# A change to a kernel

A Trainium2 kernel in raw Bass. Each change is traced through the code before it is run; then its result is given, and at the end why.

## The inputs

The reference program's inputs, by name, type and shape:

~~~text
x: float32 [8, 256, 512]
ctx_2048: float32 [8, 256, 512]
L0_attn_Wq: float32 [512, 512]
L0_attn_Wk: float32 [512, 128]
L0_attn_Wv: float32 [512, 128]
L0_attn_Wo: float32 [512, 512]
L0_xattn_Wq: float32 [512, 512]
L0_xattn_bq: float32 [512]
L0_xattn_Wk: float32 [512, 512]
L0_xattn_bk: float32 [512]
L0_xattn_Wv: float32 [512, 512]
L0_xattn_bv: float32 [512]
L0_xattn_Wo: float32 [512, 512]
L0_xattn_bo: float32 [512]
L0_ffn_gate_weight: float32 [64, 512]
L0_ffn_inv_mapping: int32 [8, 8]
L0_ffn_mask_up_W: float32 [8, 512, 8]
L0_ffn_gate_W: float32 [8, 352, 512]
L0_ffn_gate_qa: float32 [8, 8, 8, 512]
L0_ffn_gate_qb: float32 [8, 8, 352, 8]
L0_ffn_gate_scale: float32 [8, 352]
L0_ffn_up_W: float32 [8, 352, 512]
L0_ffn_up_qa: float32 [8, 8, 8, 512]
L0_ffn_up_qb: float32 [8, 8, 352, 8]
L0_ffn_up_scale: float32 [8, 352]
L0_ffn_down_W: float32 [8, 512, 352]
L0_ffn_down_qa: float32 [8, 8, 8, 352]
L0_ffn_down_qb: float32 [8, 8, 512, 8]
L0_ffn_down_scale: float32 [8, 512]
L0_ffn_sh_gate_W: float32 [704, 512]
L0_ffn_sh_up_W: float32 [704, 512]
L0_ffn_sh_down_W: float32 [512, 704]
~~~

## The kernel

This version passes the check below. Parts that the changes do not touch are left out, as marked.

~~~python
from contextlib import ExitStack
import concourse.bass as bass
from concourse import mybir
ALU = mybir.AluOpType
ACT = mybir.ActivationFunctionType
F32, F32R = mybir.dt.float32, mybir.dt.float32r
AX_X = mybir.AxisListType.X
P = 128
B, S, D = 8, 256, 512
T = B * S
NT = T // P
KC = D // P
TB = 512
NB = T // TB
F, K8, R8, I = 8, 8, 8, 352
# ... lines 16 to 24 left out
KV, G, HD = 4, 4, 32
NEG = -1e30
NH = KV * G
# ... lines 28 to 36 left out
        body(b, False, False)
    body(B - 1, False, True)
class Steps:
    def __init__(self, eng, sem, per, turn):
        self.eng, self.sem, self.per, self.turn, self.n = eng, sem, per, turn, 0
    def did(self, instruction):
        instruction.then_inc(self.sem, 1)
        self.n += 1
    def settle(self):
        self.eng.wait_ge(self.sem, self.turn * self.per + self.n)
    def close(self):
        assert self.n == self.per, self.n
def alone(eng, past):
    eng.sem_inc(past, 1)
class Splitter:
    def __init__(self, nc, ctx):
        self.nc = nc
        self.landed = [ctx.enter_context(nc.semaphore(f"weights_landed{n}")) for n in range(4)]
        self.loads = [0] * 4
        self.high, self.low = ctx.enter_context(nc.semaphore("split_high")), ctx.enter_context(nc.semaphore("split_low"))
        self.done = 0
    def split(self, loads, sync=None, gpsimd=None):
        nc, before = self.nc, self.done
        with ExitStack() as ctx:
            raws = [ctx.enter_context(nc.sbuf_tensor(f"land_{hi.tensor.name}", list(hi.shape), F32)) for _, hi, _ in loads]
            block = ctx.enter_context(nc.Block())
            for n in range(len(loads)):
                self.loads[n] += 1
            @block.sync
            def _(sp):
                for n, (src, _, _) in enumerate(loads):
                    sp.dma_start(raws[n][:], src).then_inc(self.landed[n], 16)
                if sync:
                    sync(sp)
            if gpsimd:
                block.gpsimd(gpsimd)
            @block.scalar
            def _(act):
                for n, (_, hi, _) in enumerate(loads):
                    act.wait_ge(self.landed[n], 16 * self.loads[n])
                    nc.scalar.activation(hi, raws[n][:], ACT.Copy).then_inc(self.high, 1)
            @block.vector
            def _(dve):
                for n, (_, hi, lo) in enumerate(loads):
                    dve.wait_ge(self.high, before + n + 1)
                    nc.vector.tensor_tensor(lo, raws[n][:], hi.bitcast(F32), ALU.subtract).then_inc(self.low, 1)
                dve.wait_ge(self.low, before + len(loads))
            self.done += len(loads)
def attention(nc, splitter, A, ident, bo, x2T, xtok):
    with ExitStack() as ctx:
        def sb(name, shape, dt=F32):
            return ctx.enter_context(nc.sbuf_tensor(name, shape, dt))
        def sem(name):
            return ctx.enter_context(nc.semaphore(name))
        WQH, WQL = sb("WQH", [P, KC, D], F32R), sb("WQL", [P, KC, D], F32R)
        WKH, WKL = sb("WKH", [P, KC, P], F32R), sb("WKL", [P, KC, P], F32R)
        WOH, WOL = sb("WOH", [P, G, D], F32R), sb("WOL", [P, G, D], F32R)
        wv = sb("wv_sb", [P, KC, P])
        identR = sb("identR", [P, P], F32R)
        mask_f = sb("mask_f", [P, KV, P + S])
        mask0, mask1 = sb("mask0", [P, KV, P], F32R), sb("mask1", [P, 2, S], F32R)
        xT, x_in = sb("xT_raw", [P, KC, S]), sb("x_raw", [P, 2, D])
        XH, XL = sb("aXH", [P, KC, S], F32R), sb("aXL", [P, KC, S], F32R)
        QH, QL = sb("QH", [P, G, S], F32R), sb("QL", [P, G, S], F32R)
        KH, KL = sb("KH", [P, KV, S], F32R), sb("KL", [P, KV, S], F32R)
        V = sb("V", [P, 2, P])
        p0, p1 = sb("p0", [P, 2, KV, P]), sb("p1", [P, 2, KV, S])
        PT = sb("PT", [P, 2, KV, 3 * P])
        OH, OL = sb("OH", [P, G, S], F32R), sb("OL", [P, G, S], F32R)
        nm, sums, rinv = (sb(n, [P, 2, 8]) for n in ("nm", "sums", "rinv"))
        xs = sb("xs", [P, 2, D])
        st, mv, ve, rstd, half = sb("st", [P, 2, 6]), sb("mv", [P, 2, 2]), sb("ve", [P, 2]), sb("rstd", [P, 2]), sb("half", [P, 2])
        s_ps = [ctx.enter_context(nc.psum_tensor(f"s_ps{i}", [P, 512], F32)) for i in range(3)]
        t_ps = [ctx.enter_context(nc.psum_tensor(f"t_ps{i}", [P, 4, P], F32)) for i in range(3)]
        j_ps = [ctx.enter_context(nc.psum_tensor(f"j_ps{i}", [P, 512], F32)) for i in range(2)]
        l_w, l_x, l_xt = sem("l_w"), sem("l_x"), sem("l_xt")
        consts, const_r, past = sem("consts"), sem("const_r"), sem("past")
        xh_rdy, xl_rdy = sem("a_xh"), sem("a_xl")
        proj_done, hi_rdy, lo_rdy, v_rdy = sem("proj_done"), sem("hi_rdy"), sem("lo_rdy"), sem("v_rdy")
        s_done, max_rdy, exp_done, rinv_rdy, norm_rdy = (sem(n) for n in ("s_done", "max_rdy", "exp_done", "rinv_rdy", "norm_rdy"))
# ... lines 117 to 123 stand in the diff
        def first_loads(sp):
            sp.dma_start(xT[:], A["xT"][:, :, 0:S]).then_inc(l_xt, 16)
            sp.dma_start(x_in[:], A["x"][0:S, :].rearrange("(i p) n -> p i n", p=P)).then_inc(l_x, 16)
            sp.dma_start(wv[:], A["wv"]).then_inc(l_w, 16)
            sp.dma_start(bo[:], A["xbo"].partition_broadcast(P)).then_inc(l_w, 16)
        def constants(pool):
            nc.gpsimd.memset(mask_f[:], 0.0).then_inc(consts, 1)
            nc.gpsimd.memset(half[:], -0.5).then_inc(consts, 1)
            nc.gpsimd.memset(KH[:].bitcast(F32), 0.0).then_inc(consts, 1)
            nc.gpsimd.memset(KL[:].bitcast(F32), 0.0).then_inc(consts, 1)
            pool.wait_ge(consts, 1)
            nc.gpsimd.affine_select(out=mask_f[:, :, 0:P], in_=mask_f[:, :, 0:P], compare_op=ALU.is_ge, fill=NEG,
                                    base=0, pattern=[[0, KV], [-1, P]], channel_multiplier=1).then_inc(consts, 1)
            nc.gpsimd.affine_select(out=mask_f[:, 0:2, P:P + S], in_=mask_f[:, 0:2, P:P + S], compare_op=ALU.is_ge, fill=NEG,
                                    base=P, pattern=[[0, 2], [-1, S]], channel_multiplier=1).then_inc(consts, 1)
        splitter.split([(A["wk"], WKH[:], WKL[:]), (A["wq"], WQH[:], WQL[:]), (A["wo"], WOH[:], WOL[:])], first_loads, constants)
        block = ctx.enter_context(nc.Block())
        @block.sync
        def _(sp):
            def batch(b, first, last):
                if not last:
                    sp.wait_ge(proj_done, NPJ * (b + 1))
                    alone(sp, past)
                    sp.dma_start(xT[:], A["xT"][:, :, bass.ds((b + 1) * S, S)]).then_inc(l_xt, 16)
                    sp.wait_ge(r_rdy, 2 * (b + 1))
                    alone(sp, past)
                    sp.dma_start(x_in[:], A["x"][bass.ds((b + 1) * S, S), :].rearrange("(i p) n -> p i n", p=P)).then_inc(l_x, 16)
            over_batches(sp, batch)
        @block.gpsimd
        def _(pool):
            pool.wait_ge(l_w, 32)
            def rows_out(b):
                for i in range(2):
                    pool.wait_ge(xs_rdy, 2 * b + i + 1)
                    alone(pool, past)
                    nc.gpsimd.tensor_tensor(xtok[:, bass.ds(2 * b + i, 1), :], xs[:, i:i + 1, :], bo[:].unsqueeze(1),
                                            ALU.add).then_inc(xtok_rdy, 1)
            def batch(b, first, last):
                for g in range(G):
                    u = g % 2
                    pool.wait_ge(rinv_rdy, G * b + g + 1)
                    nc.gpsimd.tensor_tensor(p0[:, u], p0[:, u], rinv[:, u, 0:4].unsqueeze(2).to_broadcast([P, KV, P]), ALU.mult)
                    nc.gpsimd.tensor_tensor(p1[:, u], p1[:, u], rinv[:, u, 4:8].unsqueeze(2).to_broadcast([P, KV, S]),
                                            ALU.mult).then_inc(norm_rdy, 1)
                    if g == 1 and not first:
                        rows_out(b - 1)
                for i in range(2):
                    pool.wait_ge(ve_rdy, 2 * b + i + 1)
                    nc.gpsimd.tensor_tensor(rstd[:, i:i + 1], ve[:, i:i + 1], half[:, i:i + 1], ALU.pow).then_inc(rstd_rdy, 1)
                if last:
                    rows_out(b)
            over_batches(pool, batch)
        @block.scalar
        def _(act):
            copy = lambda out, src: nc.scalar.activation(out, src, ACT.Copy)
            def split_x(b):
                act.wait_ge(l_xt, 16 * (b + 1))
                after(act, proj_done, NPJ * b)
                copy(XH[:], xT[:]).then_inc(xh_rdy, 1)
            def k_high(b):
                act.wait_ge(proj_done, NPJ * b + 1)
                after(act, s_done, U * G * b)
                for kv in range(KV):
                    rows = slice(HD * kv, HD * kv + HD)
                    done = copy(KH[rows, kv, :], s_ps[0][rows, 0:S])
                done.then_inc(hi_rdy, 1)
            def q_high(b, g):
                act.wait_ge(proj_done, NPJ * b + g + 2)
                nc.scalar.activation(QH[:, g, :], s_ps[(g + 1) % 3][:, 0:S], ACT.Copy, scale=SCALE).then_inc(hi_rdy, 1)
            def v_copy(b):
                act.wait_ge(proj_done, NPJ * b + NPJ)
                copy(V[:].rearrange("p i v -> p (i v)"), j_ps[0][:, 0:S]).then_inc(v_rdy, 1)
            def exps(b, g):
                u = g % 2
                for unit, kvs in enumerate(((0, 1, 2, 3), (0, 1), (2, 3))):
                    act.wait_ge(max_rdy, U * (G * b + g) + unit + 1)
                    for kv in kvs:
                        n = kv if unit == 0 else 4 + kv
                        probs, keys = (p0, P) if unit == 0 else (p1, S)
                        at = (kv - kvs[0]) * keys
                        done = nc.scalar.activation(probs[:, u, kv, :], s_ps[unit][:, at:at + keys], ACT.Exp,
                                                    bias=nm[:, u, n:n + 1], accum_out=sums[:, u, n:n + 1])
                    done.then_inc(exp_done, 1)
            def pt_copy(b, g):
                act.wait_ge(t_done, G * b + g + 1)
                copy(PT[:, g % 2, :, 0:P], t_ps[0][:])
                copy(PT[:, g % 2, :, 2 * P:3 * P], t_ps[2][:]).then_inc(pt_act, 1)
            def o_copy(b, g):
                act.wait_ge(o_done, G * b + g + 1)
                copy(OH[:, g, :], j_ps[g % 2][:, 0:S]).then_inc(oh_rdy, 1)
            def features_out(b):
                for i in range(2):
                    act.wait_ge(xt_done, 2 * b + i + 1)
                    alone(act, past)
                    copy(x2T[:, 0:2, bass.ds(b * S + i * P, P)], t_ps[i][:, 0:2, :]).then_inc(xt_act, 1)
            act.wait_ge(consts, 6)
            copy(mask0[:], mask_f[:, :, 0:P]).then_inc(const_r, 1)
            copy(mask1[:], mask_f[:, 0:2, P:P + S]).then_inc(const_r, 1)
            copy(identR[:], ident[:]).then_inc(const_r, 1)
            split_x(0)
            k_high(0)
            for g in range(G):
# ... lines 226 to 257 left out
        def _(dve):
# ... lines 259 to 262 left out
            def k_low(b):
                dve.wait_ge(hi_rdy, (G + 1) * b + 1)
                for kv in range(KV):
                    rows = slice(HD * kv, HD * kv + HD)
                    done = sub(KL[rows, kv, :], s_ps[0][rows, 0:S], KH[rows, kv, :].bitcast(F32))
                done.then_inc(lo_rdy, 1)
            def q_low(b, g):
                dve.wait_ge(hi_rdy, (G + 1) * b + g + 2)
                nc.vector.scalar_tensor_tensor(QL[:, g, :], s_ps[(g + 1) % 3][:, 0:S], SCALE, QH[:, g, :].bitcast(F32),
                                               ALU.mult, ALU.subtract).then_inc(lo_rdy, 1)
            def maximum(b, g, unit):
                u = g % 2
                at, heads = ((0, 4), (4, 2), (6, 2))[unit]
                dve.wait_ge(s_done, U * (G * b + g) + unit + 1)
                nc.vector.tensor_reduce(nm[:, u, at:at + heads], s_ps[unit][:].rearrange("p (v s) -> p v s", v=heads), AX_X,
                                        ALU.max, negate=True).then_inc(max_rdy, 1)
            def reciprocals(b, g):
                u = g % 2
                dve.wait_ge(exp_done, U * (G * b + g + 1))
                nc.vector.reciprocal(rinv[:, u, :], sums[:, u, :]).then_inc(rinv_rdy, 1)
            def pt_copy(b, g):
                dve.wait_ge(t_done, G * b + g + 1)
                nc.vector.tensor_copy(PT[:, g % 2, :, P:2 * P], t_ps[1][:]).then_inc(pt_dve, 1)
            def o_low(b, g):
                dve.wait_ge(oh_rdy, G * b + g + 1)
# ... lines 288 to 293 left out
            def features_out(b):
                for i in range(2):
                    dve.wait_ge(xt_act, 2 * b + i + 1)
                    alone(dve, past)
# ... lines 298 to 300 left out
            for g in range(G):
                q_low(0, g)
            def batch(b, first, last):
                own = Steps(dve, dve_steps, 2 * 2, b)
                def maxima(g):
                    for unit in range(U):
                        maximum(b, g, unit)
                maximum(b, 0, 0)
                if not first:
                    norm_out(b - 1)
                maximum(b, 0, 1)
                maximum(b, 0, 2)
                if not first:
                    features_out(b - 1)
                reciprocals(b, 0)
                maxima(1)
                reciprocals(b, 1)
                pt_copy(b, 0)
                maxima(2)
                if not last:
                    split_x(b + 1)
                reciprocals(b, 2)
                o_low(b, 0)
                pt_copy(b, 1)
                maxima(3)
                reciprocals(b, 3)
                o_low(b, 1)
                pt_copy(b, 2)
                if not last:
                    k_low(b + 1)
                o_low(b, 2)
                if not last:
                    q_low(b + 1, 0)
                    q_low(b + 1, 1)
                pt_copy(b, 3)
                if not last:
                    q_low(b + 1, 2)
                    q_low(b + 1, 3)
                o_low(b, 3)
                dve.wait_ge(l_x, 16 * (b + 1))
                after(dve, xtok_rdy, 2 * b)
                for i in range(2):
                    dve.wait_ge(wo_done, 2 * b + i + 1)
                    nc.vector.tensor_tensor(xs[:, i, :], j_ps[i][:], x_in[:, i, :], ALU.add).then_inc(r_rdy, 1)
                    dve.wait_ge(r_rdy, 2 * b + i + 1)
                    own.did(nc.vector.bn_stats(st[:, i, :], xs[:, i, :]))
                    own.settle()
                    alone(dve, past)
                    own.did(nc.vector.bn_aggr(mv[:, i, :], st[:, i, :]))
                    own.settle()
                    nc.vector.tensor_scalar(ve[:, i:i + 1], mv[:, i, 1:2], EPS, None, ALU.add).then_inc(ve_rdy, 1)
                own.close()
                if last:
                    norm_out(b)
                    features_out(b)
            over_batches(dve, batch)
        @block.tensor
        def _(pe):
            mm = nc.tensor.matmul
            def three(out, wh, wl, xh, xl, first, last):
                mm(out, wh, xh, start=first, stop=False)
                mm(out, wh, xl, start=False, stop=False)
                return mm(out, wl, xh, start=False, stop=last)
            def keys(b):
                pe.wait_ge(xl_rdy, b + 1)
                after(pe, exp_done, U * (G * b - 1) + 1 if not isinstance(b, int) or b else 0)
                for k in range(KC):
                    done = three(s_ps[0][:, 0:S], WKH[:, k, :], WKL[:, k, :], XH[:, k, :], XL[:, k, :], k == 0, k == KC - 1)
                done.then_inc(proj_done, 1)
            def queries(b, g):
                if g < 2:
                    after(pe, exp_done, U * (G * b - 1) + g + 2 if not isinstance(b, int) or b else 0)
                else:
                    pe.wait_ge(lo_rdy, (G + 1) * b + g - 1)
                for k in range(KC):
                    c = slice(g * P, (g + 1) * P)
                    done = three(s_ps[(g + 1) % 3][:, 0:S], WQH[:, k, c], WQL[:, k, c], XH[:, k, :], XL[:, k, :], k == 0, k == KC - 1)
                done.then_inc(proj_done, 1)
            def vals(b):
                after(pe, r_rdy, 2 * b - 1)
                for i in range(2):
                    for k in range(KC):
                        done = mm(j_ps[0][:, i * P:(i + 1) * P], xT[:, k, i * P:(i + 1) * P], wv[:, k, :],
# ... lines 384 to 399 stand in the diff
                after(pe, pt_act, G * b + g)
                after(pe, pt_dve, G * b + g)
                if g == 0:
                    after(pe, xt_dve, 2 * b)
                for kv in range(KV):
                    nc.tensor.transpose(t_ps[0][:, kv, :], p0[:, u, kv, :], ident[:])
                    nc.tensor.transpose(t_ps[1][:, kv, :], p1[:, u, kv, 0:P], ident[:])
                    done = nc.tensor.transpose(t_ps[2][:, kv, :], p1[:, u, kv, P:S], ident[:])
                done.then_inc(t_done, 1)
            def values(b, g):
                u = g % 2
                pe.wait_ge(pt_act, G * b + g + 1)
                pe.wait_ge(pt_dve, G * b + g + 1)
                if g == 0:
                    pe.wait_ge(v_rdy, b + 1)
                if g < 2:
                    after(pe, r_rdy, 2 * b)
                else:
                    pe.wait_ge(ol_rdy, G * b + g - 1)
                for kv in range(KV):
                    mm(j_ps[g % 2][HD * kv:HD * kv + HD, 0:S], V[:, 0, HD * kv:HD * kv + HD], PT[:, u, kv, 0:S],
                       start=True, stop=False)
                for kv in range(KV):
                    done = mm(j_ps[g % 2][HD * kv:HD * kv + HD, P:S], V[:, 1, HD * kv:HD * kv + HD], PT[:, u, kv, S:S + P],
                              start=False, stop=True)
                done.then_inc(o_done, 1)
            def outputs(b):
                for i in range(2):
                    for g in range(G):
                        t = slice(i * P, (i + 1) * P)
                        if i == 0:
                            pe.wait_ge(ol_rdy, G * b + g + 1)
                        done = three(j_ps[i][:], OH[:, g, t], OL[:, g, t], WOH[:, g, :], WOL[:, g, :], g == 0, g == G - 1)
                    done.then_inc(wo_done, 1)
            def turn_rows(b):
                pe.wait_ge(pt_act, G * (b + 1))
                pe.wait_ge(pt_dve, G * (b + 1))
                for i in range(2):
                    pe.wait_ge(xs_rdy, 2 * b + i + 1)
                    for c in range(KC):
                        done = nc.tensor.transpose(t_ps[i][:, c, :], xs[:, i, c * P:(c + 1) * P], ident[:])
                    done.then_inc(xt_done, 1)
            pe.wait_ge(l_w, 32)
            pe.wait_ge(const_r, 3)
            keys(0)
            for g in range(G):
                queries(0, g)
            def batch(b, first, last):
                scores(b, 0)
                if not first:
                    turn_rows(b - 1)
                scores(b, 1)
                vals(b)
                turn(b, 0)
                scores(b, 2)
                values(b, 0)
                turn(b, 1)
                scores(b, 3)
                values(b, 1)
                turn(b, 2)
                if last:
                    values(b, 2)
                    turn(b, 3)
                    values(b, 3)
                else:
                    keys(b + 1)
                    values(b, 2)
                    queries(b + 1, 0)
                    queries(b + 1, 1)
                    turn(b, 3)
                    queries(b + 1, 2)
                    queries(b + 1, 3)
                    values(b, 3)
                outputs(b)
                if last:
                    turn_rows(b)
            over_batches(pe, batch)
def cross(nc, splitter, A, ident, x2T, xtok):
    with ExitStack() as ctx:
        def sb(name, shape, dt=F32):
            return ctx.enter_context(nc.sbuf_tensor(name, shape, dt))
        def sem(name):
            return ctx.enter_context(nc.semaphore(name))
# ... lines 483 to 487 left out
        apart_f, apart, identR = sb("apart_f", [P, 8, 2, NH]), sb("apart", [P, 8, 2, NH], F32R), sb("xidentR", [P, P], F32R)
        PB = sb("pb", [P, 32, 4, 2 * NH])
        l_c, l_b, consts, const_r = sem("l_c"), sem("l_b"), sem("x_consts"), sem("x_const_r")
# ... lines 491 to 511 left out
        VR, VT = sb("vr", [P, 2, NH, HD]), sb("xVT", [P, 32, HD])
        pr = sb("pr", [P, 4, 8, 32])
        top, sums, rinv = (sb("x" + n, [P, 4, 8]) for n in ("top", "sums", "rinv"))
# ... lines 515 to 520 left out
        past = sem("x_past")
        ch_rdy, cl_rdy, xh_rdy, xl_rdy = sem("x_ch"), sem("x_cl"), sem("x_xh"), sem("x_xl")
        proj_done, kt_rdy, vr_rdy, qt_rdy = sem("x_proj"), sem("x_kt"), sem("x_vr"), sem("x_qt")
        kb_rdy, vb_rdy, qb_rdy = sem("x_kb"), sem("x_vb"), sem("x_qb")
        s_done, max_rdy, sub_rdy, exp_done, sum_rdy, rinv_rdy, norm_rdy = (
            sem("x_" + n) for n in ("s_done", "max_rdy", "sub_rdy", "exp_done", "sum_rdy", "rinv_rdy", "norm_rdy"))
        vt_rdy, pb_rdy, o_done, oh_rdy, ol_rdy = (sem("x_" + n) for n in ("vt_rdy", "pb_rdy", "o_done", "oh_rdy", "ol_rdy"))
        wo_done, r_rdy, ve_rdy, rstd_rdy, xs_rdy, xt_done, xt_rdy, xtok_rdy = (
            sem("x_" + n) for n in ("wo_done", "r_rdy", "ve_rdy", "rstd_rdy", "xs_rdy", "xt_done", "xt_rdy", "xtok_rdy"))
        dve_steps = sem("x_dve_steps")
# ... lines 531 to 541 left out
        def _(sp):
            def context(b):
                sp.wait_ge(cl_rdy, b)
                alone(sp, past)
# ... lines 546 to 551 left out
        def _(pool):
# ... lines 553 to 562 left out
            def divide(b, w):
                pool.wait_ge(rinv_rdy, 2 * b + w + 1)
                part = slice(2 * w, 2 * w + 2)
# ... lines 566 to 570 left out
            def rows_out(b, i):
                pool.wait_ge(xs_rdy, 2 * b + i + 1)
                alone(pool, past)
# ... lines 574 to 605 left out
        def _(act):
# ... lines 607 to 611 left out
            def x_high(b):
                after(act, proj_done, NPJ * b)
                if not isinstance(b, int):
                    alone(act, past)
# ... lines 616 to 620 left out
            def exps(b, w):
                act.wait_ge(sub_rdy, 2 * b + w + 1)
                nc.scalar.activation(pr[:, 2 * w:2 * w + 2], pr[:, 2 * w:2 * w + 2], ACT.Exp).then_inc(exp_done, 1)
# ... lines 624 to 628 left out
            def features_out(b, i):
                act.wait_ge(xt_done, 2 * b + i + 1)
                alone(act, past)
# ... lines 632 to 634 left out
            copy(identR[:], ident[:]).then_inc(const_r, 1)
# ... lines 636 to 661 left out
        def _(dve):
# ... lines 663 to 666 left out
            def x_low(b):
                dve.wait_ge(xh_rdy, b + 1)
                if not isinstance(b, int):
                    alone(dve, past)
                sub(XL[:], x2T[:, :, bass.ds(b * S, S)], XH[:].bitcast(F32)).then_inc(xl_rdy, 1)
            def keys_turned(b, s):
                dve.wait_ge(proj_done, NPJ * b + s + 1)
                after(dve, s_done, b)
                nc.vector.transpose(TK[:, s], j_ps[s][:].rearrange("p (h d) -> p h d", h=NH)).then_inc(kt_rdy, 1)
            def queries_turned(b, s):
                dve.wait_ge(proj_done, NPJ * b + 4 + s + 1)
                after(dve, s_done, b)
# ... lines 679 to 683 left out
            def less_maxima(b, w):
                part = slice(2 * w, 2 * w + 2)
                dve.wait_ge(s_done, b + 1)
# ... lines 687 to 689 left out
            def reciprocals(b, w):
                part = slice(2 * w, 2 * w + 2)
                dve.wait_ge(exp_done, 2 * b + w + 1)
# ... lines 693 to 695 left out
            def probs_turned(b, w):
                dve.wait_ge(norm_rdy, 2 * b + w + 1)
                for g in range(4):
                    rows = slice(32 * g, 32 * g + 32)
                    done = nc.vector.transpose(PB[rows, 16 * w:16 * w + 16, g, :],
                                               pr[rows, 2 * w:2 * w + 2].rearrange("p k m h -> p (k m) h"))
# ... lines 702 to 707 left out
            def residual(b, i, own):
# ... lines 709 to 716 left out
                alone(dve, past)
# ... lines 718 to 733 left out
            def batch(b, first, last):
                own = Steps(dve, dve_steps, 4, b)
# ... lines 736 to 766 left out
        def _(pe):
            mm = nc.tensor.matmul
            def three(out, wh, wl, xh, xl, first, last):
                mm(out, wh, xh, start=first, stop=False)
                mm(out, wh, xl, start=False, stop=False)
                return mm(out, wl, xh, start=False, stop=last)
            def project(b, n):
# ... lines 774 to 780 left out
                elif n == 2:
                    after(pe, qt_rdy, 2 * b)
                elif n < 5:
# ... lines 784 to 788 left out
                t = slice(s * P, (s + 1) * P)
                for k in range(KC):
                    done = three(j_ps[n % 3][:], xh[:, k, t], xl[:, k, t], WH[w][:, k, :], WL[w][:, k, :], k == 0, k == KC - 1)
                done.then_inc(proj_done, 1)
            def scores(b):
                after(pe, sub_rdy, 2 * b)
                for k in range(4):
                    mm(so_ps[:, k, 0:S], identR[:], apart[:].rearrange("p m u h -> p (m u h)"), start=True, stop=False,
                       skip_group_check=True)
                pe.wait_ge(kb_rdy, 2 * (b + 1))
                pe.wait_ge(qb_rdy, 2 * (b + 1))
                alone(pe, past)
                for m in range(8):
                    for n in range(4):
                        for g in range(4):
                            k, rows = (n + g) % 4, slice(32 * g, 32 * g + 32)
                            done = mm(so_ps[rows, k, 32 * m:32 * m + 32], TQ[rows, :, :, 8 * k + m].rearrange("p s h -> p (s h)"),
                                      TK[rows, :, :, 8 * k + m].rearrange("p s h -> p (s h)"), start=False, stop=True,
                                      skip_group_check=True)
                done.then_inc(s_done, 1)
            def values(b):
# ... lines 810 to 812 left out
                alone(pe, past)
                for k in range(4):
                    for m in range(8):
                        t = 8 * k + m
                        for j in range(4):
                            out = so_ps[32 * j:32 * j + 32, k, S:2 * S].rearrange("p (x m) -> p x m", m=8)[:, :, m]
                            probs = PB[:, t].rearrange("p g (x j) -> p x g j", j=4)[:, :, :, j]
                            done = mm(out, VT[:, t, :], probs, start=True, stop=True, skip_group_check=True)
                done.then_inc(o_done, 1)
            def outputs(b, i, projected):
# ... lines 823 to 827 left out
                for k in range(KC):
                    done = three(j_ps[i][:], OH[:, i, k, :], OL[:, i, k, :], WOH[:, k, :], WOL[:, k, :], k == 0, k == KC - 1)
# ... lines 830 to 859 left out
class Landing:
    def __init__(self, nc, ctx, A):
        self.nc, self.A = nc, A
        self.gu = [ctx.enter_context(nc.sbuf_tensor(f"gu_raw{j}", [P, KC, 2, M], F32)) for j, M in enumerate(ITILES)]
# ... lines 864 to 867 left out
        at, M = KC * 2 * P * j, ITILES[j]
# ... lines 869 to 878 left out
def experts(nc, A, landing, ident, x2T, xtok, scal, soft_f, soft_hl):
    F32, F32R = mybir.dt.float32, mybir.dt.float32r
    with ExitStack() as ctx:
        def sb(name, shape, dt=F32):
            return ctx.enter_context(nc.sbuf_tensor(name, shape, dt))
        def sem(name):
            return ctx.enter_context(nc.semaphore(name))
        MUS = sb("MUS", [72, D], F32R)
        QAH, QAL = sb("QAH", [P, KC, P], F32R), sb("QAL", [P, KC, P], F32R)
        GUH = [sb(f"GUH{j}", [P, KC, 2, M], F32R) for j, M in enumerate(ITILES)]
        GUL = [sb(f"GUL{j}", [P, KC, 2, M], F32R) for j, M in enumerate(ITILES)]
# ... lines 890 to 905 left out
        with ExitStack() as router:
            def rt(name, shape, dt=F32):
                return router.enter_context(nc.sbuf_tensor(name, shape, dt))
# ... lines 909 to 927 left out
        l_mu, l_qa, l_qb, l_qd, l_db = (sem(n) for n in ("l_mu", "l_qa", "l_qb", "l_qd", "l_db"))
        l_wrep, l_ws = [sem(f"l_wrep{b}") for b in range(2)], [sem(f"l_ws{b}") for b in range(2)]
        qb_scaled, db_scaled = sem("qb_scaled"), sem("db_scaled")
        gu_hi, dw_hi, lr_hi = sem("gu_hi"), sem("dw_hi"), sem("lr_hi")
        w_gu, w_dw, w_mu, w_qa, w_qb, w_qd, w_db = (sem(n) for n in ("w_gu", "w_dw", "w_mu", "w_qa", "w_qb", "w_qd", "w_db"))
        pool_consts = sem("pool_consts")
        xe_done, qa_done, gu_done, qd_done, y_done = (sem(n) for n in ("xe_done", "qa_done", "gu_done", "qd_done", "y_done"))
        xe_rdy, xh_rdy, xl_rdy = sem("xe_rdy"), sem("xh_rdy"), sem("xl_rdy")
        low_rdy, gu2_hi, gu2_rdy, d_hi, d_rdy = (sem(n) for n in ("low_rdy", "gu2_hi", "gu2_rdy", "d_hi", "d_rdy"))
        lowd_rdy, lowd_sum, qd_read = sem("lowd_rdy"), sem("lowd_sum"), sem("qd_read")
        silu_rdy, h_rdy, hh_rdy, hl_rdy, y_added, sf_rdy = (sem(n) for n in ("silu_rdy", "h_rdy", "hh_rdy", "hl_rdy", "y_added", "sf_rdy"))
        stats, ve_rdy, rstd_rdy, out_rdy, stored = (sem("f_" + n) for n in ("stats", "ve_rdy", "rstd_rdy", "out_rdy", "stored"))
        l_gate, l_inv, gate_hi, gate_lo = (sem(n) for n in ("l_gate", "l_inv", "gate_hi", "gate_lo"))
        lg_done, lg_rdy, tok_done, tok_rdy = (sem("g_" + n) for n in ("lg_done", "lg_rdy", "tok_done", "tok_rdy"))
        ex_rdy, soft_e, wd_rdy, wdT_done, wdT_rdy, flat_done, flat_rdy = (
            sem("g_" + n) for n in ("ex_rdy", "soft_e", "wd_rdy", "wdT_done", "wdT_rdy", "flat_done", "flat_rdy"))
        z_rdy, z_exp, soft_rdy, sT_done, sT_rdy, sh_rdy, sl_rdy, soft_stored, g_steps = (
            sem("g_" + n) for n in ("z_rdy", "z_exp", "soft_rdy", "sT_done", "sT_rdy", "sh_rdy", "sl_rdy", "soft_stored", "steps"))
# ... lines 946 to 962 left out
        def _(sp):
# ... lines 964 to 990 left out
            def store_soft(h):
                toks = slice(h * 2 * TB, (h + 1) * 2 * TB)
# ... lines 993 to 1062 left out
        def _(act):
# ... lines 1064 to 1118 left out
            def body(e, routed, nxt):
                f = e - 2
                for tb in range(NB):
# ... lines 1122 to 1137 left out
                    for j, M in enumerate(ITILES):
# ... lines 1139 to 1187 left out
        def _(dve):
# ... lines 1189 to 1304 left out
            def body(e, routed, nxt):
# ... lines 1306 to 1309 left out
                for tb in range(NB):
# ... lines 1311 to 1339 left out
                    for j, M in enumerate(ITILES):
# ... lines 1341 to 1418 left out
        def _(pe):
            mm = nc.tensor.matmul
            def three(out, wh, wl, xh, xl, first, last):
                mm(out, wh, xh, start=first, stop=False)
                mm(out, wh, xl, start=False, stop=False)
                return mm(out, wl, xh, start=False, stop=last)
            def logits(tb):
                if tb == 0:
                    pe.wait_ge(gate_lo, 1)
                elif tb < NB - 1:
# ... lines 1429 to 1431 left out
                for k in range(KC):
                    for n, (w, x) in enumerate(((GH, XH), (GH, XL), (GL, XH), (GL, XL))):
                        last = mm(qa_ps[0:E, :], w[:, k, :], x[:, k, :], start=(k == 0 and n == 0), stop=(k == KC - 1 and n == 3))
# ... lines 1435 to 1445 left out
            def picked_turned(h, b):
# ... lines 1447 to 1449 left out
                elif b == 0:
# ... lines 1451 to 1454 left out
            def mapped(h):
# ... lines 1456 to 1460 left out
                for i in range(HN):
                    last = mm(qd_ps[:, i * E:(i + 1) * E], tT[:, i // 4, i % 4 * P:(i % 4 + 1) * P], sel[:], start=True, stop=True)
                last.then_inc(flat_done, 1)
            def soft_turned(h, b):
# ... lines 1465 to 1467 left out
                elif b == 0:
# ... lines 1469 to 1488 left out
            def XE(f, tb, at, k, routed):
# ... lines 1490 to 1492 left out
                mm(xe_ps(k, at, routed)[:], MUS[:, k * P:(k + 1) * P], ws[:, tb % 2, :],
                   start=True, stop=True).then_inc(xe_done, 1)
            def body(e, routed, nxt):
                f = e - 2
                for tb in range(NB):
# ... lines 1498 to 1501 left out
                    if routed:
# ... lines 1503 to 1508 left out
                        for k in range(KC):
                            last = three(qa_ps[:], QAH[:, k, :], QAL[:, k, :], XH[:, k, :], XL[:, k, :], k == 0, k == KC - 1)
# ... lines 1511 to 1513 left out
                    for j, M in enumerate(ITILES):
# ... lines 1515 to 1519 left out
                        for c in range(2):
                            for k in range(KC):
                                last = three(pair[b][c][0:M, :], GUH[j][:, k, c, :], GUL[j][:, k, c, :],
                                             XH[:, k, :], XL[:, k, :], k == 0, k == KC - 1 and not routed)
                        if routed:
# ... lines 1525 to 1527 left out
                            cols = slice(j * P, j * P + M)
                            for c, S2 in ((0, G2), (1, U2)):
                                mm(pair[b][c][0:M, :], QBH[:, c, cols], S2[:], start=False, stop=False)
                                last = mm(pair[b][c][0:M, :], QBL[:, c, cols], S2[:], start=False, stop=True)
# ... lines 1532 to 1538 left out
                    def down(i, js, first=False, stop=False):
                        out = rows_ps(i, routed)[:]
                        t = slice(i * P, (i + 1) * P)
                        if first and not routed:
                            after(pe, y_added, 4 * s + i - 1)
                        elif first and routed:
# ... lines 1545 to 1547 left out
                        for j in js:
                            M = ITILES[j]
                            pe.wait_ge(hl_rdy, NI * s + j + 1)
                            last = three(out, HH[0:M, j, t], HL[0:M, j, t], DWH[0:M, j, :], DWL[0:M, j, :],
                                         first and j == js[0], stop and j == js[-1])
                        return last
                    def tail(i):
                        t = slice(i * P, (i + 1) * P)
                        return three(rows_ps(i, True)[:], HH[:, NI - 1, t], HL[:, NI - 1, t], DWH[:, NI - 1, :], DWL[:, NI - 1, :], False, False)
                    def down_low(i):
                        t = slice(i * P, (i + 1) * P)
                        mm(rows_ps(i, True)[:], DL[:, t], DBB[:], start=False, stop=True).then_inc(y_done, 1)
# ... lines 1560 to 1565 left out
                    if routed:
# ... lines 1567 to 1571 left out
                        elif isinstance(n, int) and n == 0:
                            pe.wait_ge(flat_rdy, 2)
                        for j, M in enumerate(ITILES):
                            pe.wait_ge(hl_rdy, NI * s + j + 1)
                            mm(qd_ps[:], QD[0:M, j, :], HH[0:M, j, :], start=j == 0, stop=False)
                            last = mm(qd_ps[:], QD[0:M, j, :], HL[0:M, j, :], start=False, stop=j == NI - 1)
# ... lines 1578 to 1628 left out
def lay_out(inputs):
# ... lines 1630 to 1634 left out
    out = {
# ... lines 1636 to 1638 left out
        "wq": by_chunk(a["L0_attn_Wq"].reshape(D, KV, G, HD).transpose(0, 2, 1, 3).reshape(D, D)),
        "wk": by_chunk(a["L0_attn_Wk"]),
        "wv": by_chunk(a["L0_attn_Wv"]),
        "wo": by_chunk(a["L0_attn_Wo"].reshape(KV, G, HD, D).transpose(1, 0, 2, 3).reshape(D, D)),
        "xbqk": np.stack([a["L0_xattn_b" + n].reshape(NH, HD) for n in "qk"]).transpose(2, 0, 1),
# ... lines 1644 to 1653 left out
    out["gu"] = np.concatenate([pair[..., j * P:j * P + m].reshape(2 + F, P, -1) for j, m in enumerate(ITILES)], axis=2)
# ... lines 1655 to 1673 left out
~~~

## The check

Each version is built for the chip and then run in the instruction-level simulator with its race detector on. The run must end, and the outputs must be finite and agree with the reference within bounds. A version can fail by a data race, a semaphore race, a deadlock, NaN or inf, wrong values, a read of memory that it has not written, or a refusal by the build. The simulator fills memory that was never written with NaN and refuses most reads of bytes that still belong to an earlier tile. The race detector takes semaphore waits and drains, with what follows from them, as order. Queue order serves between TensorE's matmuls and transposes, except in the row-tile case below; on another engine it does not order a compute instruction's write after an earlier compute instruction's read, whatever the distance. It also counts as data races, when nothing orders them, two engines on one PSUM bank and 32-partition quadrant, reads included; two matmuls from different row tiles of one tiling mode into one bank and quadrant; and two Pool instructions in which different Q7 cores both read or both write the same 16 partitions, the cores being counted from each operand's start partition. A wait on an engine's compute instruction covers its earlier compute instructions. Most reads of SBUF or PSUM bytes last written under another tensor's name are refused, padding included.

## Change 1, to the kernel above

~~~diff
--- before.py
+++ after.py
@@ -117,7 +117,7 @@
         t_done, pt_act, pt_dve, o_done, oh_rdy, ol_rdy = (sem(n) for n in ("t_done", "pt_act", "pt_dve", "o_done", "oh_rdy", "ol_rdy"))
         wo_done, r_rdy, ve_rdy, rstd_rdy, xs_rdy, xt_done, xt_act, xt_dve, xtok_rdy = (
             sem(n) for n in ("wo_done", "r_rdy", "ve_rdy", "rstd_rdy", "xs_rdy", "xt_done", "xt_act", "xt_dve", "xtok_rdy"))
-        dve_steps = sem("dve_steps")
+        dve_steps, half_done = sem("dve_steps"), sem("half_done")
         NPJ = G + 2
         U = 3
         SCALE = HD ** -0.5
@@ -384,16 +384,28 @@
                                   start=(k == 0), stop=(k == KC - 1), skip_group_check=True)
                 done.then_inc(proj_done, 1)
             def scores(b, g):
-                for unit, i, kv, keys, m in ((0, 0, slice(0, 4), slice(0, P), mask0), (1, 1, slice(0, 2), slice(0, S), mask1),
-                                             (2, 1, slice(2, 4), slice(0, S), mask1)):
-                    if g >= 1:
-                        pe.wait_ge(exp_done, U * (G * b + g - 1) + unit + 1)
-                    elif unit == 0:
-                        pe.wait_ge(lo_rdy, (G + 1) * (b + 1))
-                    q = slice(i * P, (i + 1) * P)
-                    out = s_ps[unit][:].rearrange("p (v s) -> p v s", v=4 if unit == 0 else 2)
-                    three(out, QH[:, g, q], QL[:, g, q], KH[:, kv, keys], KL[:, kv, keys], True, False)
-                    mm(out, identR[:], m[:], start=False, stop=True).then_inc(s_done, 1)
+                def late(first_kv):
+                    alone(pe, past)
+                    for n, (Q, K) in enumerate(((QH, KH), (QL, KH), (QH, KL))):
+                        for kv in (first_kv, first_kv + 2):
+                            rows = slice(HD * kv, HD * kv + HD)
+                            done = mm(s_ps[1 + kv // 2][:, kv % 2 * S:(kv % 2 + 1) * S], Q[rows, g, P:S], K[rows, kv, :],
+                                      start=n == 0 and first_kv == 0, stop=False, skip_group_check=True)
+                            if first_kv == 0 and n == 2:
+                                done.then_inc(half_done, 1)
+                if g >= 1:
+                    pe.wait_ge(exp_done, U * (G * b + g - 1) + U)
+                else:
+                    pe.wait_ge(lo_rdy, (G + 1) * (b + 1))
+                late(0)
+                out = s_ps[0][:].rearrange("p (v s) -> p v s", v=4)
+                three(out, QH[:, g, 0:P], QL[:, g, 0:P], KH[:, :, 0:P], KL[:, :, 0:P], True, False)
+                mm(out, identR[:], mask0[:], start=False, stop=True).then_inc(s_done, 1)
+                pe.wait_ge(half_done, 2 * (G * b + g + 1))
+                late(1)
+                for unit in (1, 2):
+                    mm(s_ps[unit][:].rearrange("p (v s) -> p v s", v=2), identR[:], mask1[:], start=False, stop=True,
+                       skip_group_check=True).then_inc(s_done, 1)
             def turn(b, g):
                 u = g % 2
                 pe.wait_ge(norm_rdy, G * b + g + 1)
~~~

### Trace

1. The diff, hunk by hunk.
 - Hunk 1 adds the semaphore `half_done` beside `dve_steps`.
 - Hunk 2 rewrites `scores(b, g)`. The three-unit loop becomes `late(0)`, the unit 0 matmuls into `s_ps[0]`, a wait on `half_done`, `late(1)`, and two mask matmuls into `s_ps[1]` and `s_ps[2]`. It touches `QH/QL/KH/KL` in 32-row slices, `exp_done`, `lo_rdy`, `s_done` and `past`.

2. Semaphore `half_done`. `done.then_inc(half_done, 1)` fires where `first_kv == 0 and n == 2`, for kv 0 and kv 2, so twice per call. The wait is `2 * (G * b + g + 1)`. Values: b=0 g=0 gives 2, b=0 g=1 gives 4, b=3 g=2 gives 2*15=30, b=7 g=3 gives 64. Total increments are 2*32=64. Could one wait be met by a later call's increment? The next call's increments are issued after this wait, so each wait needs exactly every increment so far. The two increments come from different row tiles with unknown relative order, but both are required. It closes.

3. Shapes and meaning. For kv=3: `rows` is 96:128, the stationary `Q[rows, g, P:S]` is [32,128], the moving `K[rows, kv, :]` is [32,256], and the output `s_ps[2][:, 256:512]` is [128,256] fp32, half of a 2 KiB bank. kv=0 goes to `s_ps[1]` 0:256, kv=1 to `s_ps[1]` 256:512, kv=2 to `s_ps[2]` 0:256. The old unit 1 used `slice(0, 2)` and unit 2 `slice(2, 4)`, the same places. The old contraction ran over 128 rows. `k_high` and `k_low` fill only `KH[rows, kv, :]` and `KL[rows, kv, :]` with rows 32kv, and the rest is memset to 0.0. Cutting to the 32 rows therefore drops only zero products. The pairs (QH,KH), (QL,KH), (QH,KL) are the three of `three`, reordered. The values match up to rounding.

4. Accumulation bits. Is `start` right for kv 1 and 3, which never set it? `late(0)` n=0 kv=0 has start=True into `s_ps[1]` columns 0:256 with M=128. By the Trainium skill's PSUM page, the first_mm matmul clears the bits of the whole bank over the written quadrants, here all four. Columns 256:512 then have clear bits, so `late(1)` n=0 overwrites and n=1,2 add. kv=2 and kv=3 do the same in `s_ps[2]`. No second start reaches those banks within the call: `three(out, ..., True, False)` starts only in `s_ps[0]`. The mask matmuls have start=False over all 512 columns, where every bit is set, so they add. Stale contents never enter.

5. Row tiles in one bank. `late(0)` interleaves row tile 0 into `s_ps[1]` and row tile 2 into `s_ps[2]`: different banks. Within one bank the three matmuls are of one row tile, where queue order serves. `late(1)` puts row tile 1 into `s_ps[1]` and row tile 3 into `s_ps[2]`. Can row tile 1 meet row tile 0 there? `pe.wait_ge(half_done, ...)` stands between, and it needs the n=2 matmuls of both earlier tiles, which are the last of their tiles. It closes, also against an overwrite of cleared bits out of order.

6. Row tile to full array. After `late(1)`, the mask matmul with `identR[:]` (K=128) writes `s_ps[1]` with no wait on row tile 1. Is this a race? The check names different row tiles of one tiling mode; a 128-row matmul is another mode and its row groups include group 1. The TensorE page says MATMULs start and end in program order. The `cross` scores hold the mirror case: `identR` full matmuls into `so_ps`, then 32-row matmuls, with only `kb_rdy` and `qb_rdy` waits between, neither incremented by those matmuls in printed lines. The stated rule covers the direction used here too. Some residue of risk remains, since the mirror is not the same direction.

7. Overwriting the banks between engines. At g>=1, `late(0)` writes `s_ps[1]` and `s_ps[2]` first, so all of group g-1's readers must be finished. The wait is `U * (G*b + g - 1) + U`: b=0 g=1 gives 3, all three `done.then_inc(exp_done, 1)` of `exps(0, 0)`. `maximum` reads precede the exps through `max_rdy`. At g=0, `lo_rdy` at 5(b+1) covers `k_low` and the four `q_low`. Each of those follows the ACT read through `hi_rdy`. Queries 0, 1 and 3 used `s_ps[1]`, `s_ps[2]`, `s_ps[1]`, so every reader is done. No bank conflict.

8. Completion seen by readers. `s_done` still rises in the order unit 0, 1, 2, three per call. `maximum(b, g, unit)` waits `U*(G*b+g)+unit+1`. The unit 1 increment sits on the mask matmul into `s_ps[1]`, after both row tiles of that bank, and the wait covers earlier matmuls. Overwriting `KH` waits `after(act, s_done, U*G*b)`, whose last increment is unit 2's mask matmul, behind every read of `KH/KL`. `QH/QL` are rewritten after `proj_done` of the next batch's queries, later on the PE queue. It closes.

9. Deadlock. Unit 0 of g now waits for all exps of g-1 rather than the first unit. Does any exp of g-1 need unit 0 of g? DVE runs `maxima(1)` after `reciprocals(b, 0)`, which itself needs all three exps of group 0. `scores(b, 2)` follows `turn(b, 0)`, so `pt_copy(b, 0)` has its `t_done` first. The left-out ACT order could matter only if it needed a later group's score inside an earlier group's exps, but `exps` takes only its own group's `max_rdy`. At g=0 `turn_rows(b - 1)` still follows all three units, as before. The `half_done` wait is on matmuls already queued in front. No cycle.

10. Legality and names. 32-row operands start at 0, 32, 64, 96, allowed row groups; output starts at partition 0 with M=128, so the column mask is full, as float32r forces anyway. Both operands keep F32R. `skip_group_check` stands on every matmul to `s_ps[1]` and `s_ps[2]` here, and the mask ones end with stop=True. `alone(pe, past)` follows each wait before the row-tiled matmuls, as in `cross`; `past` is not waited on in printed lines. All bytes read were written by the same writers as before. Whether the builder accepts an F32R 32x128 tile is not shown by a printed line; the Trainium skill lists no ban on row tiling for it.

11. Weighing. No fault was found. The riskiest access is `late(1)` into the banks of `late(0)` from other row tiles, closed by `pe.wait_ge(half_done, 2 * (G * b + g + 1))`. Next is the full-array mask matmul behind the row tiles, closed by queue order across different tiling modes. The forecast is a pass, with a PSUM race across row tiles as the main remaining doubt.

Verdict before the run: it passes the check (chance of passing: 83 in 100).

### Result

The version passed the check. It also gave the right result on a Trainium2 chip.

## Why change 1 passed

A near version failed with a data race:

~~~text
PsumBankConflict: PSUM bank conflict (core 0): PE WRITE(s_ps1) and the earlier PE WRITE(s_ps1) both use PSUM bank 1, partitions 0-31, and nothing orders them: the earlier instruction is PE instruction #65 and engine PE is only synchronized with PE instructions through #60. PSUM collision: two Tensor Engine matmuls from different row tiles (stationary operands at SBUF partitions 0 and 32, tiling mode 32x128) write the same PSUM bank quadrant (partitions 0-127 and 0-127) without ordering. The PE array runs different row tiles of one tiling mode concurrently; on trn2 this is NRT error 1004 (PSUM_COLLISION) at 4 or more fp32 columns per matmul and silently wrong sums at 1-2 columns.
[cut]
~~~

From that version to this one:

~~~diff
--- before.py
+++ after.py
@@ -118,5 +118,5 @@
         wo_done, r_rdy, ve_rdy, rstd_rdy, xs_rdy, xt_done, xt_act, xt_dve, xtok_rdy = (
             sem(n) for n in ("wo_done", "r_rdy", "ve_rdy", "rstd_rdy", "xs_rdy", "xt_done", "xt_act", "xt_dve", "xtok_rdy"))
-        dve_steps = sem("dve_steps")
+        dve_steps, half_done = sem("dve_steps"), sem("half_done")
         NPJ = G + 2
         U = 3
@@ -390,6 +390,8 @@
                         for kv in (first_kv, first_kv + 2):
                             rows = slice(HD * kv, HD * kv + HD)
-                            mm(s_ps[1 + kv // 2][:, kv % 2 * S:(kv % 2 + 1) * S], Q[rows, g, P:S], K[rows, kv, :],
-                               start=n == 0, stop=False, skip_group_check=True)
+                            done = mm(s_ps[1 + kv // 2][:, kv % 2 * S:(kv % 2 + 1) * S], Q[rows, g, P:S], K[rows, kv, :],
+                                      start=n == 0 and first_kv == 0, stop=False, skip_group_check=True)
+                            if first_kv == 0 and n == 2:
+                                done.then_inc(half_done, 1)
                 if g >= 1:
                     pe.wait_ge(exp_done, U * (G * b + g - 1) + U)
@@ -400,4 +402,5 @@
                 three(out, QH[:, g, 0:P], QL[:, g, 0:P], KH[:, :, 0:P], KL[:, :, 0:P], True, False)
                 mm(out, identR[:], mask0[:], start=False, stop=True).then_inc(s_done, 1)
+                pe.wait_ge(half_done, 2 * (G * b + g + 1))
                 late(1)
                 for unit in (1, 2):
~~~

The easiest place to break is `late(1)`. It writes columns 256:512 of `s_ps[1]` and `s_ps[2]` from row tiles 1 and 3, while `late(0)` wrote columns 0:256 of the same two banks from row tiles 0 and 2. All four outputs cover 128 partitions, so bank and quadrants coincide although the columns do not.

The deciding rule is in the near version's message and on the Trainium skill's PSUM page: different row tiles of one tiling mode may not write one bank and quadrant unordered, and queue order does not serve there. The message names `s_ps1`, stationary operands at partitions 0 and 32 and mode 32x128, which fits kv 0 against kv 1. In the near version only the unit 0 matmuls stood between the two halves. Here `pe.wait_ge(half_done, 2 * (G * b + g + 1))` orders them: both n=2 matmuls of `late(0)` increment, two per call.

The same diff limits `start` to `first_kv == 0`. A start in `late(1)` would clear the whole bank's bits, so by the PSUM page the mask matmul would overwrite the finished columns 0:256 instead of adding. The printed message reports only the race, so no run shown here bears that fault out. The mask matmuls follow in another tiling mode, where the check accepts queue order.

The trace in hindsight. The forecast was right. Step 5 decided it, with step 4 for the start flags. Step 2 says the two increments have "unknown relative order"; the TensorE page says matmuls complete in program order. Needing both increments is sound either way, and that order does not prevent a collision, since the page has row tiles overlapping. The other numbers recount: 2, 4, 30 and 64 for `half_done`, 3 for `exp_done`, 5(b+1) for `lo_rdy`.

Step 9 rested partly on the left-out ACT order, and step 10 left open whether an F32R 32x128 tile builds. The result settles both, and the mask matmul doubt of step 6: the build, the check and the chip accepted this version.

To carry over. When a full-row matmul is split into 32-row tiles that share a PSUM bank and quadrant, check for a semaphore wait or an explicit drain between different row tiles in each bank and quadrant, and, where a later matmul still adds onto them, that only the first of them carries the start flag.
